# A change to a kernel

A Trainium2 kernel in raw Bass. Each change is traced through the code before it is run; then its result is given, and at the end why.

## The inputs

From the reference program:

~~~python
kernel_name = 'mk_conv_seq_d1_conv_nchw256_136b67'
_drawn_inputs = setup_inputs
def setup_inputs(seed: int = 0):
    np.random.seed(seed)
    _w = jnp.asarray
    def _rec_inputs():
        import jax
        import jax.numpy as jnp
        _gk = jax.random.key(seed)
        x = -0.0002928 + 1 * jax.random.normal(jax.random.fold_in(_gk, 1), (4, 256, 64, 64), jnp.float32)
        return x
    x = _rec_inputs()
    def _L0_conv_setup():
        import jax, jax.numpy as jnp
        import numpy as np
        B, C, H, W = (4, 256, 64, 64)
        CK = C // 8
        key = jax.random.key(seed)
        ks = jax.random.split(key, 9)
        s = 0.02
        return {'x': jax.random.normal(ks[0], (B, C, H, W), dtype=jnp.float32), 'Wq': jax.random.normal(ks[1], (CK, C), dtype=jnp.float32) * s, 'bq': jnp.zeros((CK,), dtype=jnp.float32), 'Wk': jax.random.normal(ks[2], (CK, C), dtype=jnp.float32) * s, 'bk': jnp.zeros((CK,), dtype=jnp.float32), 'Wv': jax.random.normal(ks[3], (C, C), dtype=jnp.float32) * s, 'bv': jnp.zeros((C,), dtype=jnp.float32), 'gamma': jnp.asarray(0.01, dtype=jnp.float32), 'Wf': jax.random.normal(ks[4], (C, 2 * C), dtype=jnp.float32) * s, 'bf': jnp.zeros((C,), dtype=jnp.float32)}
    _L0_conv_all = _L0_conv_setup()
    _L0_conv_in = {k: v for k, v in _L0_conv_all.items() if k in ('Wq', 'bq', 'Wk', 'bk', 'Wv', 'bv', 'gamma', 'Wf', 'bf', )}
    del _L0_conv_all
    return {
        "x": x,
        "L0_conv_Wq": _L0_conv_in["Wq"],
        "L0_conv_bq": _L0_conv_in["bq"],
        "L0_conv_Wk": _L0_conv_in["Wk"],
        "L0_conv_bk": _L0_conv_in["bk"],
        "L0_conv_Wv": _L0_conv_in["Wv"],
        "L0_conv_bv": _L0_conv_in["bv"],
        "L0_conv_gamma": _L0_conv_in["gamma"],
        "L0_conv_Wf": _L0_conv_in["Wf"],
        "L0_conv_bf": _L0_conv_in["bf"],
    }
def setup_inputs(seed=0):
    import zlib
    import numpy as np
    out = dict(_drawn_inputs(seed))
    spreads = {'L0_conv_bq': (0.0, 2.0),
     'L0_conv_bk': (0.0, 2.0),
     'L0_conv_bv': (0.0, 2.0),
     'L0_conv_bf': (0.0, 0.1)}
    factors = {'L0_conv_Wq': 25.934, 'L0_conv_Wk': 25.584, 'L0_conv_Wv': 25.517}
    for name, (base, spread) in spreads.items():
        noise = np.random.default_rng([zlib.crc32(name.encode()), seed]).standard_normal(out[name].shape)
        drawn = base * np.exp(spread * noise) if base else spread * noise
        out[name] = jnp.asarray(drawn.astype(out[name].dtype))
    for name, factor in factors.items():
        out[name] = (out[name] * factor).astype(out[name].dtype)
    return out
~~~

## The kernel

This version passes the check below.

~~~python
import concourse.bass as bass
from concourse import mybir
from contextlib import ExitStack
F32 = mybir.dt.float32
F32R = mybir.dt.float32r
ALU = mybir.AluOpType
ACT = mybir.ActivationFunctionType
AX_X = mybir.AxisListType.X
P = 128
W = 512
def attention_conv(nc, x, wkqT, wv, wf1T, wf2T, vectors, out):
    IMAGES, C_IN, N = x.shape
    CK = wkqT.shape[1] // 2
    VECTORS = vectors.shape[1]
    KT = C_IN // P
    CHUNKS = N // W
    JT = N // P
    PAIRS = JT // 2
    QT = W // P
    JC = W // P
    MAXMM = QT * CHUNKS
    R3 = 3 * CK
    RM = R3 + 2
    SCALE = float(CK) ** -0.5
    LAST = CHUNKS - 1
    PB = 4
    FIN_SLOT = 11
    IP = 4
    assert C_IN == KT * P == 2 * P and R3 == 96 and CHUNKS == 8 and PAIRS == 16
    x_v = x.rearrange("b (k p) n -> b p k n", p=P)
    out_v = out.rearrange("b (k p) n -> b p k n", p=P)
    with ExitStack() as ctx:
        def sb(name, shape, dt):
            return ctx.enter_context(nc.sbuf_tensor(name, shape, dt))
        def sem(name):
            return ctx.enter_context(nc.semaphore(name))
        keys = sb("keys", [RM, N], F32R)
        queries = sb("queries", [RM, N], F32R)
        q_stat = sb("q_stat", [R3, W], F32R)
        val_hi = sb("val_hi", [P, JT, C_IN], F32R)
        val_lo = sb("val_lo", [P, JT, C_IN], F32R)
        conv = sb("conv", [P, KT, N], F32)
        xf = sb("xf", [P, 2, KT, W], F32)
        probs = sb("probs", [P, PB, 2, W], F32)
        hi = sb("hi", [P, 2, 2, W], F32R)
        lo = sb("lo", [P, 2, 2, W], F32R)
        acc = sb("acc", [P, 2, W], F32)
        acc_sum = sb("acc_sum", [P, W], F32)
        acc_hi = sb("acc_hi", [P, W], F32R)
        acc_lo = sb("acc_lo", [P, W], F32R)
        o_raw = sb("o_raw", [P, KT, W], F32)
        part_max = sb("part_max", [P, QT, CHUNKS], F32)
        cols = sb("cols", [P, QT, RM], F32R)
        inv_sum = sb("inv_sum", [P, W], F32)
        neg_max = sb("neg_max", [P, QT, 1], F32)
        wvf_hi = sb("wvf_hi", [P, KT, C_IN], F32R)
        wvf_lo = sb("wvf_lo", [P, KT, C_IN], F32R)
        wf2_hi = sb("wf2_hi", [P, KT, C_IN], F32R)
        wf2_lo = sb("wf2_lo", [P, KT, C_IN], F32R)
        wkq_hi = sb("wkq_hi", [P, KT, 4, CK], F32R)
        wkq_lo = sb("wkq_lo", [P, KT, 4, CK], F32R)
        kq = sb("kq", [P, W], F32R)
        place_k = sb("place_k", [P, R3], F32R)
        place_q = sb("place_q", [P, R3], F32R)
        ident = sb("ident", [P, P], F32R)
        ones = sb("ones", [P, P], F32R)
        vec = sb("vec", [P, VECTORS], F32)
        bv_c, bf_c, gam = vec[:, 0:KT], vec[:, KT:2 * KT], vec[:, 2 * KT:2 * KT + 1]
        bkq = vec[:, 2 * KT + 1:2 * KT + 2]
        bias = sb("bias", [P, KT], F32)
        raw = conv[:, 0, :]
        wv_raw = raw[:, 0:512].rearrange("p (k n) -> p k n", k=KT)
        wf1_raw = raw[:, 512:1024].rearrange("p (k n) -> p k n", k=KT)
        wf2_raw = raw[:, 1024:1536].rearrange("p (k n) -> p k n", k=KT)
        wkq_raw = raw[:, 1536:1536 + KT * 2 * CK].rearrange("p (k n) -> p k n", k=KT)
        id_raw = raw[:, 1792:1920]
        ps_s = ctx.enter_context(nc.psum_tensor("ps_s", [P, 4, W], F32))
        ps_m = ctx.enter_context(nc.psum_tensor("ps_m", [P, 2, W], F32))
        ps_o = ctx.enter_context(nc.psum_tensor("ps_o", [P, KT, W], F32))
        wkq_loaded, wvf_loaded, wf2_loaded = sem("wkq_loaded"), sem("wvf_loaded"), sem("wf2_loaded")
        vec_loaded = sem("vec_loaded")
        id_zeroed = sem("id_zeroed")
        id_made = sem("id_made")
        wkq_hi_done, wf2_hi_done = sem("wkq_hi_done"), sem("wf2_hi_done")
        wkq_split, wf2_split = sem("wkq_split"), sem("wf2_split")
        w_split = sem("w_split")
        wvf_ready = sem("wvf_ready")
        wvf_hi_done = sem("wvf_hi_done")
        consts_done = sem("consts_done")
        x_loaded = [sem(f"x_loaded{i}") for i in range(2)]
        x_hi_done = sem("x_hi_done")
        x_split = sem("x_split")
        kq_ready, kq_hi_done, kq_split = sem("kq_ready"), sem("kq_hi_done"), sem("kq_split")
        k_placed, q_placed, k_out, q_out = sem("k_placed"), sem("q_placed"), sem("k_out"), sem("q_out")
        conv_ready, conv_done = sem("conv_ready"), sem("conv_done")
        v_ready, v_hi_done, v_free = sem("v_ready"), sem("v_hi_done"), sem("v_free")
        q_stat_ready = sem("q_stat_ready")
        m_ready, m_free = sem("m_ready"), sem("m_free")
        neg_max_done, cols_hi_done, cols_ready = sem("neg_max_done"), sem("cols_hi_done"), sem("cols_ready")
        rows_ready, max_rows_copied = sem("rows_ready"), sem("max_rows_copied")
        s_ready, probs_done, exp_done = sem("s_ready"), sem("probs_done"), sem("exp_done")
        p_hi_done, p_lo_done, pv_done = sem("p_hi_done"), sem("p_lo_done"), sem("pv_done")
        acc_done, acc_folded = sem("acc_done"), sem("acc_folded")
        acc_hi_done, acc_lo_done = sem("acc_hi_done"), sem("acc_lo_done")
        sums0_ready = sem("sums0_ready")
        sums_ready, inv_done, last_sums_copied = sem("sums_ready"), sem("inv_done"), sem("last_sums_copied")
        o_copied0, o_copied1, o_raw_free = sem("o_copied0"), sem("o_copied1"), sem("o_raw_free")
        o_scaled, finished = sem("o_scaled"), sem("finished")
        stored = [sem(f"stored{i}") for i in range(CHUNKS)]
        def span(n):
            return bass.ds(n * W, W)
        def snap(eng, value):
            return value if isinstance(value, int) else eng.snap(value)
        def images(eng, project, attend, finish_last):
            def project_image(b, first):
                project(b, 0, 0, None if first else 0, False)
                project(b, 0, 1, None if first else 1, False)
                with eng.Fori(1, CHUNKS // 2 - 1) as c2:
                    project(b, c2, 0, None, False)
                    project(b, c2, 1, None, False)
                project(b, CHUNKS // 2 - 1, 0, None, False)
                project(b, CHUNKS // 2 - 1, 1, None, True)
            def attend_image(b, last_image):
                attend(b, 0, True, False, last_image)
                with eng.Fori(1, LAST) as n:
                    attend(b, n, False, False, last_image)
                attend(b, LAST, False, True, last_image)
            project_image(0, True)
            with eng.Fori(0, IMAGES - 1) as b:
                attend_image(b, False)
                project_image(b + 1, False)
            attend_image(IMAGES - 1, True)
            finish_last(IMAGES * CHUNKS)
        block = ctx.enter_context(nc.Block())
        @block.sync
        def _(sp):
            def load(b, c):
                sp.dma_start(xf[:, c % 2], x_v[bass.ds(b, 1), :, :, c * W:(c + 1) * W].rearrange(
                    "b p k n -> p (b k) n")).then_inc(x_loaded[c % 2], 16)
            def store(b, n):
                sp.wait_ge(finished, b * CHUNKS + (n + 2))
                sp.dma_start(out_v[bass.ds(b, 1), :, :, n * W:(n + 1) * W].rearrange("b p k n -> p (b k) n"),
                             conv[:, :, n * W:(n + 1) * W]).then_inc(stored[n], 16)
            for c in range(CHUNKS):
                if c >= 2:
                    sp.wait_ge(x_split, c - 1)
                load(0, c)
                if c == 0:
                    sp.dma_start(vec[:], vectors).then_inc(vec_loaded, 16)
            with sp.Fori(0, IMAGES - 1) as b:
                stores = {0: (0, 1), 2: range(2, LAST), LAST: (LAST,)}
                for c in range(CHUNKS):
                    for n in stores.get(c, ()):
                        store(b, n)
                    sp.wait_ge(x_split, b * CHUNKS + (CHUNKS + c - 1))
                    sp.wait_ge(stored[c], b * 16 + 16)
                    load(b + 1, c)
            for n in range(CHUNKS):
                store(IMAGES - 1, n)
            for n in range(CHUNKS):
                sp.wait_ge(stored[n], 16 * IMAGES)
        @block.tensor
        def _(pe):
            def fold_weights():
                pe.wait_ge(wvf_loaded, 32)
                pe.wait_ge(vec_loaded, 16)
                for ct in range(KT):
                    for k in range(KT):
                        nc.tensor.matmul(ps_o[:, ct, 0:C_IN], wv_raw[:, k, ct * P:(ct + 1) * P], wf1_raw[:, k, :],
                                         start=(k == 0), stop=(k == KT - 1))
                for ot in range(KT):
                    for k in range(KT):
                        last = nc.tensor.matmul(ps_m[:, ot, 0:1], wf1_raw[:, k, ot * P:(ot + 1) * P], bv_c[:, k:k + 1],
                                                start=(k == 0), stop=(k == KT - 1))
                last.then_inc(wvf_ready, 1)
            def product3(dst, a_hi, a_lo, b_hi, b_lo, halfway=None):
                terms = [(a, b, k) for k in range(KT) for a, b in ((a_hi, b_hi), (a_hi, b_lo), (a_lo, b_hi))]
                for i, (a, b, k) in enumerate(terms):
                    if i == len(terms) // 2 and halfway:
                        halfway()
                    last = nc.tensor.matmul(dst, a(k), b(k), start=(i == 0), stop=(i == len(terms) - 1))
                return last
            def max_scores(B, k):
                i, c = k % QT, k // QT
                pe.wait_ge(m_free, B * MAXMM + k + 1)
                nc.tensor.matmul(ps_m[:, k % 2], q_stat[:, i * P:(i + 1) * P], keys[0:R3, c * W:(c + 1) * W],
                                 start=True, stop=True).then_inc(m_ready, 1)
            def project(b, c2, p, finishing, last_chunk):
                c = c2 * 2 + p
                C = snap(pe, b * CHUNKS + c)
                xh = lambda k: hi[:, p, k, :]
                xl = lambda k: lo[:, p, k, :]
                def project_kq():
                    product3(ps_s[:, 0], lambda k: wkq_hi[:, k], lambda k: wkq_lo[:, k], xh, xl).then_inc(kq_ready, 1)
                def place_kq():
                    pe.wait_ge(kq_split, C + 1)
                    nc.tensor.matmul(ps_s[0:R3, 0], place_k[:], kq[:], start=True, stop=True).then_inc(k_placed, 1)
                    nc.tensor.matmul(ps_s[0:R3, 1], place_q[:], kq[:], start=True, stop=True).then_inc(q_placed, 1)
                def convolve(ot, halfway=None):
                    product3(ps_s[:, 2 + ot], lambda k: wf2_hi[:, k, ot * P:(ot + 1) * P],
                             lambda k: wf2_lo[:, k, ot * P:(ot + 1) * P], xh, xl, halfway).then_inc(conv_ready, 1)
                def project_values(j):
                    if j % 2 == 0:
                        pe.wait_ge(v_free, C * 2 + (j // 2 + 1))
                    last = product3(ps_o[:, j // 2, (j % 2) * C_IN:(j % 2 + 1) * C_IN],
                                    lambda k: hi[:, p, k, j * P:(j + 1) * P], lambda k: lo[:, p, k, j * P:(j + 1) * P],
                                    lambda k: wvf_hi[:, k], lambda k: wvf_lo[:, k])
                    if j % 2:
                        last.then_inc(v_ready, 1)
                def max_scores_0(j):
                    if j == 0:
                        pe.wait_ge(k_out, C + 1)
                        pe.wait_ge(q_stat_ready, b * (CHUNKS + 1) + 1)
                    pe.wait_ge(m_free, b * (CHUNKS * MAXMM) + (c * QT + (j + 1)))
                    nc.tensor.matmul(ps_m[:, j % 2], q_stat[:, j * P:(j + 1) * P], keys[0:R3, span(c)],
                                     start=True, stop=True).then_inc(m_ready, 1)
                pe.wait_ge(x_split, C + 1)
                if last_chunk:
                    project_kq()
                    convolve(0)
                    convolve(1, place_kq)
                    max_scores_0(0)
                    max_scores_0(1)
                    project_values(0)
                    max_scores_0(2)
                    max_scores_0(3)
                    project_values(1)
                    project_values(2)
                    turn_columns(b * CHUNKS)
                    project_values(3)
                    pe.wait_ge(q_out, C + 1)
                    pe.wait_ge(max_rows_copied, b * CHUNKS + 1)
                    scores(0, 0)
                    pe.wait_ge(conv_done, C * 2 + 2)
                    scores(0, 1)
                    return
                very_first = isinstance(C, int) and C == 0
                if very_first:
                    pe.wait_ge(wkq_split, 1)
                project_kq()
                if very_first:
                    fold_weights()
                    pe.wait_ge(wf2_split, 1)
                convolve(0)
                if finishing == 0:
                    sum_probs(b * CHUNKS)
                convolve(1, place_kq)
                if very_first:
                    pe.wait_ge(w_split, 1)
                if finishing == 0:
                    pe.wait_ge(o_copied0, b * CHUNKS)
                    pe.wait_ge(o_copied1, b * CHUNKS)
                for j in range(JC):
                    project_values(j)
                    if j == JC - 1:
                        pe.wait_ge(q_out, C + 1)
                        pe.wait_ge(conv_done, C * 2 + 2)
                    if j == 1 and finishing == 0:
                        pe.wait_ge(last_sums_copied, b)
                    max_scores_0(j)
            def turn_columns(B):
                pe.wait_ge(cols_ready, B + 1)
                for i in range(QT):
                    last = nc.tensor.matmul(ps_m[0:RM, 0, i * P:(i + 1) * P], cols[:, i, :], ident[:],
                                            start=True, stop=True)
                last.then_inc(rows_ready, 1)
            def sum_probs(B):
                pe.wait_ge(acc_lo_done, B)
                nc.tensor.matmul(ps_m[:, 1], ones[:], acc_hi[:], start=True, stop=False)
                nc.tensor.matmul(ps_m[:, 1], ones[:], acc_lo[:], start=False, stop=True).then_inc(sums_ready, 1)
            def scores(n, t):
                for h in range(2):
                    j = 2 * t + h
                    last = nc.tensor.matmul(ps_s[:, 2 * (t % 2) + h], keys[:, j * P:(j + 1) * P], queries[:, span(n)],
                                            start=True, stop=True)
                last.then_inc(s_ready, 1)
            def attend(b, n, first, last_block, last_image):
                B = snap(pe, b * CHUNKS + n)
                for t in range(PAIRS):
                    if not first and t == FIN_SLOT:
                        if not last_block:
                            pe.wait_ge(m_free, B * MAXMM + (2 * MAXMM + 2))
                        sum_probs(B)
                    if t == FIN_SLOT + 1 and not last_block:
                        turn_columns(B + 1)
                    if not first and t == FIN_SLOT + 4:
                        pe.wait_ge(inv_done, B * IP)
                    lead = {c: [(v, hi, h, c) for h in range(2) for v in (val_hi, val_lo)] for c in range(KT)}
                    trail = {c: [(val_hi, lo, h, c) for h in range(2)] for c in range(KT)}
                    if t < PAIRS - 1:
                        terms = lead[0] + lead[1] + trail[0] + trail[1]
                    else:
                        terms = lead[0] + trail[0] + lead[1] + trail[1]
                    after_lead = max(i for i, term in enumerate(terms) if term[1] is hi) + 1
                    if t == 0 and not last_block:
                        pe.wait_ge(q_stat_ready, b * (CHUNKS + 1) + (n + 2))
                        max_scores(B + 1, 0)
                        max_scores(B + 1, 1)
                    pe.wait_ge(p_hi_done, B * PAIRS + (t + 1))
                    if t == 0 and first:
                        pe.wait_ge(v_free, b * (2 * CHUNKS) + (2 * CHUNKS + 2))
                    elif t == 0:
                        pe.wait_ge(o_copied0, B)
                    for i, (v, p, h, c) in enumerate(terms):
                        if p is lo and terms[i - 1][1] is hi:
                            pe.wait_ge(p_lo_done, B * PAIRS + (t + 1))
                        if i == after_lead:
                            if t < PAIRS - 2:
                                scores(n, t + 2)
                            elif not last_block:
                                if t == PAIRS - 2:
                                    pe.wait_ge(max_rows_copied, B + 2)
                                scores(n + 1, t + 2 - PAIRS)
                        if t == 0 and i == len(lead[0]) and not first:
                            pe.wait_ge(o_copied1, B)
                        last = nc.tensor.matmul(ps_o[:, c], v[:, 2 * t + h, c * P:(c + 1) * P], p[:, t % 2, h, :],
                                                start=(t == 0 and i in (0, len(lead[0]))),
                                                stop=(t == PAIRS - 1 and i in (5, 11)))
                        if t == PAIRS - 1 and i == 5:
                            last.then_inc(sums0_ready, 1)
                        if i == len(terms) - 1:
                            last.then_inc(pv_done, 1)
                        k = 3 * t + i // 4
                        if not last_block and i % 4 == 1 and k < MAXMM and k > 1:
                            max_scores(B + 1, k)
            def finish_last(B):
                sum_probs(B)
            images(pe, project, attend, finish_last)
        @block.scalar
        def _(act):
            act.dma_start(wkq_raw, wkqT.rearrange("(k p) n -> p k n", p=P)).then_inc(wkq_loaded, 16)
            act.dma_start(wv_raw, wv.rearrange("(k p) n -> p k n", p=P)).then_inc(wvf_loaded, 16)
            act.dma_start(wf1_raw, wf1T.rearrange("(k p) n -> p k n", p=P)).then_inc(wvf_loaded, 16)
            act.dma_start(wf2_raw, wf2T.rearrange("(k p) n -> p k n", p=P)).then_inc(wf2_loaded, 16)
            act.wait_ge(id_made, 1)
            nc.scalar.activation(inv_sum[:, 0:1], id_raw[:, 0:1], ACT.Exp)
            act.wait_ge(wkq_loaded, 16)
            nc.scalar.activation(wkq_hi[:].rearrange("p k (r u) c -> p k r (u c)", r=2),
                                 wkq_raw.unsqueeze(2).broadcast_to((P, KT, 2, 2 * CK)), ACT.Copy).then_inc(wkq_hi_done, 1)
            def split_x(C, p, k, reused):
                act.wait_ge(x_loaded[p], k * 16)
                if reused:
                    act.wait_ge(v_ready, C * 2 - 2)
                nc.scalar.activation(hi[:, p], xf[:, p], ACT.Copy).then_inc(x_hi_done, 1)
            def project(b, c2, p, finishing, last_chunk):
                c = c2 * 2 + p
                C = snap(act, b * CHUNKS + c)
                if isinstance(C, int) and C == 0:
                    split_x(0, 0, 1, False)
                    act.wait_ge(wf2_loaded, 16)
                    nc.scalar.activation(wf2_hi[:], wf2_raw, ACT.Copy).then_inc(wf2_hi_done, 1)
                if finishing == 0:
                    split_acc(b * CHUNKS)
                act.wait_ge(kq_ready, C + 1)
                if isinstance(C, int) and C == 0:
                    act.wait_ge(vec_loaded, 16)
                nc.scalar.activation(kq[:], ps_s[:, 0], ACT.Identity, bias=bkq).then_inc(kq_hi_done, 1)
                if isinstance(C, int) and C == 0:
                    act.wait_ge(wvf_ready, 1)
                    nc.scalar.activation(wvf_hi[:], ps_o[:, :, 0:C_IN], ACT.Copy).then_inc(wvf_hi_done, 1)
                    act.wait_ge(w_split, 1)
                def keys_out():
                    act.wait_ge(k_placed, C + 1)
                    nc.scalar.activation(keys[0:R3, span(c)], ps_s[0:R3, 0], ACT.Copy).then_inc(k_out, 1)
                def conv_out(ot):
                    act.wait_ge(conv_ready, C * 2 + (ot + 1))
                    nc.scalar.activation(conv[:, ot, span(c)], ps_s[:, 2 + ot], ACT.Identity,
                                         bias=bias[:, ot:ot + 1]).then_inc(conv_done, 1)
                if finishing == 0:
                    act.wait_ge(sums_ready, b * CHUNKS)
                    nc.scalar.activation(inv_sum[:], ps_m[:, 1], ACT.Copy).then_inc(last_sums_copied, 1)
                if last_chunk:
                    conv_out(0)
                    keys_out()
                    conv_out(1)
                else:
                    if finishing == 0:
                        act.wait_ge(pv_done, b * (CHUNKS * PAIRS))
                    split_x(C + 1, 1 - p, b * (CHUNKS // 2) + (c2 + p) + 1, not (isinstance(c, int) and c == 0))
                    conv_out(0)
                    keys_out()
                    conv_out(1)
                for h in range(2):
                    act.wait_ge(v_ready, C * 2 + (h + 1))
                    nc.scalar.activation(val_hi[:, bass.ds(c * JC + 2 * h, 2), :],
                                         ps_o[:, h].rearrange("p (j c) -> p j c", j=2), ACT.Copy).then_inc(v_hi_done, 1)
                if last_chunk:
                    B = b * CHUNKS
                    act.wait_ge(s_ready, B * PAIRS + 1)
                    nc.scalar.activation(hi[:, 0], ps_s[:, 0:2], ACT.Exp, scale=SCALE).then_inc(p_hi_done, 1)
                    nc.scalar.activation(probs[:, 0], ps_s[:, 0:2], ACT.Exp, scale=SCALE).then_inc(probs_done, 1)
                    act.sem_inc(exp_done, 1)
                    exp(b * CHUNKS, 1, None)
            def exp(B, t, pool_count):
                banks = ps_s[:, 2 * (t % 2):2 * (t % 2) + 2]
                act.wait_ge(s_ready, B * PAIRS + (t + 1))
                nc.scalar.activation(hi[:, t % 2], banks, ACT.Exp, scale=SCALE).then_inc(p_hi_done, 1)
                if pool_count is not None:
                    act.wait_ge(acc_done, pool_count)
                nc.scalar.activation(probs[:, t % PB], banks, ACT.Exp, scale=SCALE).then_inc(probs_done, 1)
                nc.scalar.activation(banks, banks, ACT.Exp, scale=SCALE).then_inc(exp_done, 1)
            def added(B, t):
                return B * (PAIRS - 1) + max(t, 1)
            def copy_sums(B):
                act.wait_ge(sums0_ready, B)
                act.wait_ge(finished, B)
                nc.scalar.activation(o_raw[:, 0], ps_o[:, 0], ACT.Identity, scale=gam).then_inc(o_copied0, 1)
            def split_acc(B):
                act.wait_ge(acc_folded, B)
                nc.scalar.activation(acc_hi[:], acc_sum[:], ACT.Copy).then_inc(acc_hi_done, 1)
            def attend(b, n, first, last_block, last_image):
                B = snap(act, b * CHUNKS + n)
                for t in range(PAIRS):
                    if t == 2 and not first:
                        split_acc(B)
                    if t == PAIRS - 1:
                        if last_block and not last_image:
                            act.wait_ge(pv_done, B * PAIRS + (PAIRS - 1))
                            split_x(B + 1, 0, b * (CHUNKS // 2) + (CHUNKS // 2 + 1), False)
                        copy_sums(B + 1)
                    ahead = t + 2
                    if ahead < PB:
                        exp(B, ahead, None if first else B * (PAIRS - 1) + (ahead + 1 - PB))
                    elif ahead < PAIRS:
                        exp(B, ahead, added(B, ahead - PB))
                    elif not last_block:
                        exp(B + 1, ahead - PAIRS, added(B, ahead - PB))
            images(act, project, attend, split_acc)
        @block.vector
        def _(dve):
            dve.wait_ge(wkq_hi_done, 1)
            nc.vector.tensor_tensor(wkq_lo[:].rearrange("p k (r u) c -> p k r (u c)", r=2),
                                    wkq_raw.unsqueeze(2).broadcast_to((P, KT, 2, 2 * CK)),
                                    wkq_hi[:].bitcast(F32).rearrange("p k (r u) c -> p k r (u c)", r=2),
                                    ALU.subtract).then_inc(wkq_split, 1)
            def setup_constants():
                dve.wait_ge(id_made, 1)
                nc.vector.tensor_copy(ident[:], id_raw)
                for g, (from_k, from_q) in enumerate([(0, 1), (0, 3), (2, 1)]):
                    s = slice(g * CK, (g + 1) * CK)
                    nc.vector.tensor_copy(place_k[:, s], id_raw[:, from_k * CK:(from_k + 1) * CK])
                    nc.vector.tensor_copy(place_q[:, s], id_raw[:, from_q * CK:(from_q + 1) * CK])
                nc.vector.memset(ones[:].bitcast(F32), 1.0)
                nc.vector.memset(cols[:].bitcast(F32), 0.0)
                nc.vector.memset(keys[R3:RM, :].bitcast(F32), 1.0)
            def setup_wf2():
                dve.wait_ge(wf2_hi_done, 1)
                nc.vector.tensor_tensor(wf2_lo[:], wf2_raw, wf2_hi[:].bitcast(F32), ALU.subtract).then_inc(wf2_split, 1)
            def setup_values():
                dve.wait_ge(wvf_hi_done, 1)
                nc.vector.tensor_tensor(wvf_lo[:], ps_o[:, :, 0:C_IN], wvf_hi[:].bitcast(F32), ALU.subtract)
                nc.vector.scalar_tensor_tensor(bias[:], ps_m[:, :, 0], gam, bf_c, ALU.mult, ALU.add).then_inc(w_split, 1)
            dve.sem_inc(v_free, 2)
            dve.sem_inc(m_free, 2)
            def split_x(C, p):
                dve.wait_ge(x_hi_done, C + 1)
                nc.vector.tensor_tensor(lo[:, p], xf[:, p], hi[:, p].bitcast(F32), ALU.subtract).then_inc(x_split, 1)
            def chunk_max(B, i, c):
                dve.wait_ge(m_ready, B * MAXMM + (c * QT + (i + 1)))
                nc.vector.reduce_max(part_max[:, i, bass.ds(c, 1)], ps_m[:, i % 2], AX_X).then_inc(m_free, 1)
            def project(b, c2, p, finishing, last_chunk):
                c = c2 * 2 + p
                C = snap(dve, b * CHUNKS + c)
                def kq_lo():
                    dve.wait_ge(kq_hi_done, C + 1)
                    tail = kq[2 * CK:4 * CK]
                    nc.vector.scalar_tensor_tensor(tail, ps_s[2 * CK:4 * CK, 0], bkq[2 * CK:4 * CK], tail.bitcast(F32),
                                                   ALU.add, ALU.subtract).then_inc(kq_split, 1)
                def queries_out():
                    dve.wait_ge(q_placed, C + 1)
                    nc.vector.tensor_copy(queries[0:R3, span(c)], ps_s[0:R3, 1]).then_inc(q_out, 1)
                def values_lo(h):
                    dve.wait_ge(v_hi_done, C * 2 + (h + 1))
                    split_v(c, h)
                if last_chunk:
                    kq_lo()
                    queries_out()
                    chunk_max(b * CHUNKS, 0, c)
                    chunk_max(b * CHUNKS, 1, c)
                    chunk_max(b * CHUNKS, 2, c)
                    chunk_max(b * CHUNKS, 3, c)
                    max_columns(b * CHUNKS)
                    values_lo(0)
                    copy_max_rows(b * CHUNKS, 0)
                    set_q_stat(1)
                    values_lo(1)
                    dve.wait_ge(probs_done, b * CHUNKS * PAIRS + 1)
                    nc.vector.tensor_tensor(lo[:, 0], probs[:, 0], hi[:, 0].bitcast(F32), ALU.subtract).then_inc(p_lo_done, 1)
                    return
                if isinstance(C, int) and C == 0:
                    split_x(0, 0)
                    setup_wf2()
                    setup_constants()
                if finishing == 0:
                    copy_sums(b * CHUNKS)
                    split_acc(b * CHUNKS)
                kq_lo()
                if isinstance(C, int) and C == 0:
                    setup_values()
                queries_out()
                if isinstance(c, int) and c == 0:
                    dve.wait_ge(q_out, C + 1)
                    set_q_stat(0)
                split_x(C + 1, 1 - p)
                chunk_max(b * CHUNKS, 0, c)
                chunk_max(b * CHUNKS, 1, c)
                if finishing is not None:
                    invert_copied_sums(b, 2 * finishing)
                values_lo(0)
                chunk_max(b * CHUNKS, 2, c)
                if finishing is not None:
                    invert_copied_sums(b, 2 * finishing + 1)
                chunk_max(b * CHUNKS, 3, c)
                values_lo(1)
            def split_v(c, h):
                j2 = bass.ds(c * JC + 2 * h, 2)
                nc.vector.tensor_tensor(val_lo[:, j2, :], ps_o[:, h].rearrange("p (j c) -> p j c", j=2),
                                        val_hi[:, j2, :].bitcast(F32), ALU.subtract).then_inc(v_free, 1)
            def split_p(B, t):
                dve.wait_ge(exp_done, B * PAIRS + (t + 1))
                nc.vector.tensor_tensor(lo[:, t % 2], ps_s[:, 2 * (t % 2):2 * (t % 2) + 2],
                                        hi[:, t % 2].bitcast(F32), ALU.subtract).then_inc(p_lo_done, 1)
            def split_acc(B):
                dve.wait_ge(acc_hi_done, B)
                nc.vector.tensor_tensor(acc_lo[:], acc_sum[:], acc_hi[:].bitcast(F32), ALU.subtract).then_inc(acc_lo_done, 1)
            def set_q_stat(n):
                nc.vector.tensor_copy(q_stat[:], queries[0:R3, span(n)].bitcast(F32)).then_inc(q_stat_ready, 1)
            def max_columns(B):
                dve.wait_ge(m_free, B * MAXMM + (MAXMM + 2))
                nc.vector.tensor_reduce(neg_max[:], part_max[:], AX_X, ALU.max, negate=True).then_inc(neg_max_done, 1)
                dve.wait_ge(neg_max_done, B + 1)
                nc.vector.tensor_copy(cols[:, :, R3:R3 + 1], neg_max[:]).then_inc(cols_hi_done, 1)
                dve.wait_ge(cols_hi_done, B + 1)
                nc.vector.tensor_tensor(cols[:, :, R3 + 1:R3 + 2], neg_max[:], cols[:, :, R3:R3 + 1].bitcast(F32),
                                        ALU.subtract).then_inc(cols_ready, 1)
            def invert_copied_sums(b, i):
                dve.wait_ge(last_sums_copied, b)
                s = slice(i * (W // IP), (i + 1) * (W // IP))
                nc.vector.reciprocal(inv_sum[:, s], inv_sum[:, s]).then_inc(inv_done, 1)
            def invert_sums(B, parts):
                dve.wait_ge(sums_ready, B)
                for i in parts:
                    s = slice(i * (W // IP), (i + 1) * (W // IP))
                    nc.vector.reciprocal(inv_sum[:, s], ps_m[:, 1, s]).then_inc(inv_done, 1)
            def copy_max_rows(B, n):
                dve.wait_ge(rows_ready, B + 1)
                nc.vector.tensor_copy(queries[R3:RM, span(n)], ps_m[R3:RM, 0]).then_inc(max_rows_copied, 1)
            def scale_sums(B):
                dve.wait_ge(o_copied0, B)
                dve.wait_ge(o_copied1, B)
                dve.wait_ge(inv_done, B * IP)
                nc.vector.tensor_tensor(o_raw[:], o_raw[:], inv_sum[:].unsqueeze(1).broadcast_to((P, KT, W)),
                                        ALU.mult).then_inc(o_scaled, 1)
            def copy_sums(B):
                dve.wait_ge(pv_done, B * PAIRS)
                dve.wait_ge(finished, B)
                nc.vector.tensor_scalar(o_raw[:, 1], ps_o[:, 1], gam, None, ALU.mult).then_inc(o_copied1, 1)
            def attend(b, n, first, last_block, last_image):
                B = snap(dve, b * CHUNKS + n)
                for t in range(PAIRS):
                    if t == 0 and not first:
                        copy_sums(B)
                    if t == FIN_SLOT and not last_block:
                        max_columns(B + 1)
                    if t == FIN_SLOT and not first:
                        invert_sums(B, range(0, 2))
                    if t == FIN_SLOT + 1 and not last_block:
                        copy_max_rows(B + 1, n + 1)
                    if t == FIN_SLOT + 1 and not first:
                        invert_sums(B, range(2, 3))
                    if t == FIN_SLOT + 2 and not first:
                        invert_sums(B, range(3, 4))
                        scale_sums(B)
                    if t == PAIRS - 1 and not last_block:
                        set_q_stat((n + 2) % CHUNKS)
                    ks = [k for k in (3 * t, 3 * t + 1, 3 * t + 2) if k < MAXMM and not last_block]
                    for k in ks[:2]:
                        chunk_max(B + 1, k % QT, k // QT)
                    if t < PAIRS - 1 or not last_block:
                        if t > 0 or not first:
                            dve.wait_ge(pv_done, B * PAIRS + t)
                        split_p(B, t + 1)
                    for k in ks[2:]:
                        chunk_max(B + 1, k % QT, k // QT)
                    if t == 2 and not first:
                        split_acc(B)
                    if t == PAIRS - 1 and last_block and not last_image:
                        split_x(B + 1, 0)
            def finish_last(B):
                copy_sums(B)
                split_acc(B)
                invert_sums(B, range(IP))
                scale_sums(B)
                dve.wait_ge(o_scaled, B)
                dve.wait_ge(finished, B)
                nc.vector.tensor_tensor(conv[:, :, span(LAST)], conv[:, :, span(LAST)], o_raw[:],
                                        ALU.add).then_inc(finished, 1)
            images(dve, project, attend, finish_last)
        @block.gpsimd
        def _(pool):
            nc.gpsimd.memset(id_raw, 0.0).then_inc(id_zeroed, 1)
            pool.wait_ge(id_zeroed, 1)
            nc.gpsimd.affine_select(out=id_raw, in_=id_raw, compare_op=ALU.not_equal, fill=1.0, base=0,
                                    pattern=[[-1, P]], channel_multiplier=1).then_inc(id_made, 1)
            pool.sem_inc(finished, 1)
            def add(B, t):
                pool.wait_ge(probs_done, B * PAIRS + (t + 1))
                if t == 1:
                    nc.gpsimd.tensor_tensor(acc[:], probs[:, 0], probs[:, 1], ALU.add).then_inc(acc_done, 1)
                else:
                    pool.wait_ge(acc_done, B * (PAIRS - 1) + (t - 1))
                    nc.gpsimd.tensor_tensor(acc[:], acc[:], probs[:, t % PB], ALU.add).then_inc(acc_done, 1)
            def finish(B, n):
                pool.wait_ge(o_scaled, B)
                nc.gpsimd.tensor_tensor(conv[:, :, span(n)], conv[:, :, span(n)], o_raw[:], ALU.add).then_inc(finished, 1)
            def project(b, c2, p, finishing, last_chunk):
                if finishing == 0:
                    B = b * CHUNKS
                    pool.wait_ge(o_copied0, B)
                    pool.wait_ge(o_copied1, B)
                    pool.wait_ge(inv_done, B * IP)
                    nc.gpsimd.tensor_tensor(o_raw[:], o_raw[:], inv_sum[:].unsqueeze(1).broadcast_to((P, KT, W)),
                                            ALU.mult).then_inc(o_scaled, 1)
                    finish(B, LAST)
            def attend(b, n, first, last_block, last_image):
                B = snap(pool, b * CHUNKS + n)
                if first:
                    add(B, 1)
                for t in range(PAIRS):
                    if t == FIN_SLOT + 2 and not first:
                        finish(B, n - 1)
                    if t == PAIRS - 2:
                        pool.wait_ge(acc_done, B * (PAIRS - 1) + (PAIRS - 1))
                        nc.gpsimd.tensor_tensor(acc_sum[:], acc[:, 0], acc[:, 1], ALU.add).then_inc(acc_folded, 1)
                    if t < PAIRS - 2:
                        add(B, t + 2)
                    elif not last_block and t == PAIRS - 1:
                        pool.wait_ge(acc_folded, B + 1)
                        add(B + 1, 1)
            images(pool, project, attend, lambda B: None)
def kernel(**inputs):
    import numpy as np
    import concourse.bacc as bacc
    from concourse.bass_utils import run_bass_kernel_spmd
    x = np.asarray(inputs["x"])
    images, c, h, w = x.shape
    arg = {name.removeprefix("L0_conv_"): np.asarray(a) for name, a in inputs.items()}
    vectors = np.zeros((P, 2 * (c // P) + 2), np.float32)
    vectors[:, 0:c // P] = arg["bv"].reshape(-1, P).T
    vectors[:, c // P:2 * (c // P)] = arg["bf"].reshape(-1, P).T
    vectors[:, -2] = arg["gamma"]
    vectors[:, -1] = np.concatenate([arg["bk"], arg["bq"], arg["bk"], arg["bq"]])
    arrays = {
        "x": x.reshape(images, c, h * w),
        "wkqT": np.concatenate([arg["Wk"], arg["Wq"]]).T,
        "wv": arg["Wv"],
        "wf1T": arg["Wf"][:, :c].T, "wf2T": arg["Wf"][:, c:].T,
        "vectors": vectors,
    }
    arrays = {name: np.ascontiguousarray(a) for name, a in arrays.items()}
    nc = bacc.Bacc("TRN2", target_bir_lowering=False, num_devices=1)
    args = [nc.dram_tensor(name, a.shape, mybir.dt.from_np(a.dtype), kind="ExternalInput").ap()
            for name, a in arrays.items()]
    out = nc.dram_tensor("out", (images, c, h * w), F32, kind="ExternalOutput").ap()
    attention_conv(nc, *args, out)
    result = run_bass_kernel_spmd(nc, [arrays], core_ids=[0])
    return result.results[0]["out"].reshape(images, c, h, w)
~~~

## The check

Each version is built for the chip and then run in the instruction-level simulator with its race detector on. The run must end, and the outputs must be finite and agree with the reference within bounds. A version can fail by a data race, a semaphore race, a deadlock, NaN or inf, wrong values, a read of memory that it has not written, or a refusal by the build. The simulator fills memory that was never written with NaN and refuses most reads of bytes that still belong to an earlier tile.

## Change 1, to the kernel above

~~~diff
--- before.py
+++ after.py
@@ -147,6 +147,9 @@
                 load(0, c)
                 if c == 0:
                     sp.dma_start(vec[:], vectors).then_inc(vec_loaded, 16)
+                    sp.dma_start(wf2_raw, wf2T.rearrange("(k p) n -> p k n", p=P)).then_inc(wf2_loaded, 16)
+                    sp.dma_start(wv_raw, wv.rearrange("(k p) n -> p k n", p=P)).then_inc(wvf_loaded, 16)
+                    sp.dma_start(wf1_raw, wf1T.rearrange("(k p) n -> p k n", p=P)).then_inc(wvf_loaded, 16)
             with sp.Fori(0, IMAGES - 1) as b:
                 stores = {0: (0, 1), 2: range(2, LAST), LAST: (LAST,)}
                 for c in range(CHUNKS):
@@ -247,6 +250,7 @@
                 convolve(1, place_kq)
                 if very_first:
                     pe.wait_ge(w_split, 1)
+                    pe.wait_ge(consts_done, 1)
                 if finishing == 0:
                     pe.wait_ge(o_copied0, b * CHUNKS)
                     pe.wait_ge(o_copied1, b * CHUNKS)
@@ -329,9 +333,6 @@
         @block.scalar
         def _(act):
             act.dma_start(wkq_raw, wkqT.rearrange("(k p) n -> p k n", p=P)).then_inc(wkq_loaded, 16)
-            act.dma_start(wv_raw, wv.rearrange("(k p) n -> p k n", p=P)).then_inc(wvf_loaded, 16)
-            act.dma_start(wf1_raw, wf1T.rearrange("(k p) n -> p k n", p=P)).then_inc(wvf_loaded, 16)
-            act.dma_start(wf2_raw, wf2T.rearrange("(k p) n -> p k n", p=P)).then_inc(wf2_loaded, 16)
             act.wait_ge(id_made, 1)
             nc.scalar.activation(inv_sum[:, 0:1], id_raw[:, 0:1], ACT.Exp)
             act.wait_ge(wkq_loaded, 16)
@@ -362,6 +363,9 @@
                 def keys_out():
                     act.wait_ge(k_placed, C + 1)
                     nc.scalar.activation(keys[0:R3, span(c)], ps_s[0:R3, 0], ACT.Copy).then_inc(k_out, 1)
+                def queries_out():
+                    act.wait_ge(q_placed, C + 1)
+                    nc.scalar.activation(queries[0:R3, span(c)], ps_s[0:R3, 1], ACT.Copy).then_inc(q_out, 1)
                 def conv_out(ot):
                     act.wait_ge(conv_ready, C * 2 + (ot + 1))
                     nc.scalar.activation(conv[:, ot, span(c)], ps_s[:, 2 + ot], ACT.Identity,
@@ -372,6 +376,7 @@
                 if last_chunk:
                     conv_out(0)
                     keys_out()
+                    queries_out()
                     conv_out(1)
                 else:
                     if finishing == 0:
@@ -379,6 +384,7 @@
                     split_x(C + 1, 1 - p, b * (CHUNKS // 2) + (c2 + p) + 1, not (isinstance(c, int) and c == 0))
                     conv_out(0)
                     keys_out()
+                    queries_out()
                     conv_out(1)
                 for h in range(2):
                     act.wait_ge(v_ready, C * 2 + (h + 1))
@@ -440,9 +446,6 @@
                     s = slice(g * CK, (g + 1) * CK)
                     nc.vector.tensor_copy(place_k[:, s], id_raw[:, from_k * CK:(from_k + 1) * CK])
                     nc.vector.tensor_copy(place_q[:, s], id_raw[:, from_q * CK:(from_q + 1) * CK])
-                nc.vector.memset(ones[:].bitcast(F32), 1.0)
-                nc.vector.memset(cols[:].bitcast(F32), 0.0)
-                nc.vector.memset(keys[R3:RM, :].bitcast(F32), 1.0)
             def setup_wf2():
                 dve.wait_ge(wf2_hi_done, 1)
                 nc.vector.tensor_tensor(wf2_lo[:], wf2_raw, wf2_hi[:].bitcast(F32), ALU.subtract).then_inc(wf2_split, 1)
@@ -466,15 +469,11 @@
                     tail = kq[2 * CK:4 * CK]
                     nc.vector.scalar_tensor_tensor(tail, ps_s[2 * CK:4 * CK, 0], bkq[2 * CK:4 * CK], tail.bitcast(F32),
                                                    ALU.add, ALU.subtract).then_inc(kq_split, 1)
-                def queries_out():
-                    dve.wait_ge(q_placed, C + 1)
-                    nc.vector.tensor_copy(queries[0:R3, span(c)], ps_s[0:R3, 1]).then_inc(q_out, 1)
                 def values_lo(h):
                     dve.wait_ge(v_hi_done, C * 2 + (h + 1))
                     split_v(c, h)
                 if last_chunk:
                     kq_lo()
-                    queries_out()
                     chunk_max(b * CHUNKS, 0, c)
                     chunk_max(b * CHUNKS, 1, c)
                     chunk_max(b * CHUNKS, 2, c)
@@ -497,7 +496,6 @@
                 kq_lo()
                 if isinstance(C, int) and C == 0:
                     setup_values()
-                queries_out()
                 if isinstance(c, int) and c == 0:
                     dve.wait_ge(q_out, C + 1)
                     set_q_stat(0)
@@ -602,6 +600,9 @@
             pool.wait_ge(id_zeroed, 1)
             nc.gpsimd.affine_select(out=id_raw, in_=id_raw, compare_op=ALU.not_equal, fill=1.0, base=0,
                                     pattern=[[-1, P]], channel_multiplier=1).then_inc(id_made, 1)
+            nc.gpsimd.memset(cols[:].bitcast(F32), 0.0)
+            nc.gpsimd.memset(ones[:].bitcast(F32), 1.0)
+            nc.gpsimd.memset(keys[R3:RM, :].bitcast(F32), 1.0).then_inc(consts_done, 1)
             pool.sem_inc(finished, 1)
             def add(B, t):
                 pool.wait_ge(probs_done, B * PAIRS + (t + 1))
~~~

### Trace

1. The hunks, in order.
- SP: the loads of `wf2_raw`, `wv_raw`, `wf1_raw` are issued after the `vec` load; semaphores `wf2_loaded`, `wvf_loaded`.
- PE: `pe.wait_ge(consts_done, 1)` after `w_split` at C = 0.
- ACT: the three weight loads are removed; `wkq_raw` stays.
- ACT: new `queries_out`, `ps_s[0:R3, 1]` to `queries[0:96, span(c)]`, waits `q_placed`, increments `q_out`; called after `keys_out` in both branches.
- DVE: memsets of `ones`, `cols`, `keys[96:98]` removed; `queries_out` and both calls removed, with the wait `dve.wait_ge(q_placed, C + 1)`.
- POOL: the three memsets added; the last increments `consts_done`.

2. Weight loads on SP. They stand at c = 0, before any SP wait, so they cannot block. Two DMAs share `wvf_loaded`; the only wait is `pe.wait_ge(wvf_loaded, 32)`, the full count of both. `wf2_loaded` has one DMA and a wait for 16. Destinations are `raw` columns 0:512, 512:1024, 1024:1536, disjoint from `wkq_raw` (1536:1664) and `id_raw` (1792:1920). The first overwrite of `raw` is `conv_out(0)` at C = 0 on ACT, after `act.wait_ge(w_split, 1)`, which follows `wvf_ready` and the earlier `wf2_loaded` wait on ACT. All are plain fp32 copies without a cast, legal on SP.

3. POOL memsets, legality and counts. All targets are SBUF. `keys[96:98]` starts at partition 96, a quadrant start. `consts_done` had no user before: one increment, one wait for 1. The three memsets and `affine_select` touch four different regions, so the lack of a barrier between Q7 cores creates no dependency among them.

4. Are `cols` and `ones` covered? Only the third memset carries `then_inc(consts_done, 1)`. The Trainium skill, "GPSIMD Engine Reference", states that an instruction completes only when all eight cores are done with it, that idle cores also answer, and that each core starts the next instruction after finishing its share of the previous one. It also warns that consecutive Pool instructions are no barrier between cores; that concerns a Pool reader, and none exists here. So completion of the third memset means every core has passed its share of the first two. Whether the detector credits the earlier two to that increment, the Trainium skill does not say; this remains the open risk. Readers: `ones` in `sum_probs` (first at B = 1), `keys[96:98]` in `scores(0, 0)` at C = 7, `cols` in `turn_columns(0)` at C = 7 and, on DVE, in `max_columns(0)`. Those on PE are after `pe.wait_ge(consts_done, 1)`. The DVE write `cols[:, :, R3:R3 + 1]` in `max_columns(0)`, and the read of it there, follow `chunk_max`, which waits `m_ready`; the first `max_scores_0(0)` is issued after the new wait. A further Pool increment, `acc_done`, comes too late to matter for `cols`. `place_kq` runs before the new wait but reads only `place_k`, `place_q`, `kq`. ACT's `keys_out` writes partitions 0:96, disjoint from 96:98.

5. Removed DVE memsets. They carried no wait or increment. `setup_constants` keeps `dve.wait_ge(id_made, 1)`, and its copies still precede `kq_lo`, whose `kq_split` gates `place_kq`.

6. New ACT copy, operand and bank. Source PSUM fp32, destination F32R SBUF, 96 partitions from 0, the form `keys_out` has one line above. Bank 1 of `ps_s` is written by the `place_q` matmul, and `act.wait_ge(q_placed, C + 1)` follows its completion: 1 at C = 0, 4 at C = 3, 32 at C = 31. Meanwhile PE writes bank 3 (`convolve(1)`), `ps_o` and `ps_m`; DVE reads bank 0 only in `kq_lo`. No second engine is on bank 1. The next write of bank 1 is `place_kq` of C + 1, after `pe.wait_ge(q_out, C + 1)` at j = 3; in the last chunk it is `scores(0, 0)`, after the same wait. `q_out` now has ACT as its only source, one per chunk.

7. Readers of `queries[0:96]`. `set_q_stat(0)` at c = 0 sits behind `dve.wait_ge(q_out, C + 1)`. `set_q_stat(1)` in the last chunk reads span 1, written at c = 1; DVE no longer has it in its own queue. The chain: ACT `q_out` = 8b + 2, PE waits it at j = 3 of chunk 1, later `max_scores_0` increments `m_ready`, DVE's `chunk_max` waits it. At c = 7, `max_scores_0(0)` follows PE's waits `q_out >= 8b + 7` (spans 0 to 6). Span 7 is covered by `pe.wait_ge(q_out, C + 1)` before `scores(0, 0)`. DVE reads span 7 in `set_q_stat((5 + 2) % 8)` in attend n = 5, after `pv_done` waits that follow it. Every read has a chain, through PE or, for `set_q_stat(0)` at c = 0, by DVE's own `q_out` wait.

8. Overwrite by the next image. At C = 8, ACT writes span 0. Its last readers are `scores(0, ·)` and `set_q_stat((6 + 2) % 8)` = `set_q_stat(0)` on DVE at n = 6, t = 15. ACT waits `q_placed >= 9`; PE issued that matmul after `pe.wait_ge(kq_split, 9)`, incremented by DVE's `kq_lo` a whole attend block after that copy. Span 1, read by `set_q_stat(1)` at C = 7, and spans 2 to 7, read at n = 0 to 5, are earlier still. Span 7's readers `scores(7, ·)` precede the `place_q` matmul of C = 15 on PE. The Trainium skill, "TensorE: Matmul & The Clock Gate", states that matmuls start and end in program order, which puts those reads before `q_placed` = 16.

9. The removed `dve.wait_ge(q_placed, C + 1)`: what else did it order? It told DVE that `place_k` and `place_q` matmuls were done, hence `kq` read and bank 0 written. DVE's next `kq_lo` (C + 1) waits `kq_hi_done >= C + 2`, after ACT's `kq_ready` wait, after PE's later matmuls. `split_x(C + 1, 1 - p)` writes `lo[:, 1 - p]`, last read by chunk C − 1's matmuls; it waits `x_hi_done >= C + 2`, and ACT's `split_x` waits `v_ready >= 2(C + 1) − 2` = 2C, the end of chunk C − 1's `project_values(3)`. For c = 0 of a later image `reused` is False, but `act.wait_ge(pv_done, b * 128)` precedes it, and DVE waits `q_out` there too. In the last chunk the next DVE instruction is `chunk_max`, with its own `m_ready` wait.

10. Cycles? C = 0: DVE waits `q_out >= 1` before `split_x(1, 1)`. ACT reaches `queries_out` after `w_split` (DVE `setup_values`, issued before that wait), `split_x(1)` (needs `x_loaded[1]` only), `conv_out(0)`, `keys_out`; `q_placed` needs `kq_split` = 1 from `kq_lo`, also earlier. PE's `consts_done` needs POOL only. C = 8: ACT first needs `sums_ready >= 8` (`acc_lo_done` from DVE `split_acc(8)`, before `kq_lo`), `pv_done >= 128`, and `x_loaded[1]` for chunk 9. That load waits `x_split >= 8` and `stored[1]`, after `finished >= 3`, all met during attend. Middle chunk: ACT runs `keys_out`, `queries_out`, `conv_out(1)`, then waits `v_ready`; PE waits `q_out` and `conv_done` only at j = 3, and none of the three copies needs anything PE issues after `convolve(1)`. Last chunk: the same three precede the `v_ready` waits, and of these `max_scores_0(0)` needs only `k_out`. The graph stays acyclic.

11. Values. The ACT Copy writes `queries` as F32R, as the DVE copy did, from the same PSUM data; `q_stat` is copied from it. The constants are unchanged.

12. Weighing. No fault certain on any schedule was found. The riskiest new accesses are the Pool memsets of `cols` and `ones`, which carry no increment of their own; they are closed by `pe.wait_ge(consts_done, 1)` together with per-core order on POOL. If the detector did not accept that, a data race would be reported. Second comes DVE's read of ACT-written `queries`, closed by the `q_out` waits on PE and DVE. The forecast is a pass.

Verdict before the run: it passes the check (chance of passing: 80 in 100).

### Result

The version failed with a data race.

~~~text
RaceCondition: Serialization hazard (Pool instruction with Q7 core 6 writing SBUF partitions 96-111 then Pool instruction with Q7 core 0 writing SBUF partitions 96-111): the earlier instruction is Pool instruction #9 and engine Pool is only synchronized with Pool instructions through #5 when the current instruction issues; two Q7 cores both reading, or both writing, the same 16 SBUF partitions at the same time can corrupt data and hang the Pool engine (seen on trn2 hardware). Make the Pool engine wait for the earlier instruction's completion before it issues the current one.
Earlier instruction:
I-6481 :  PL Memset out=[dt.float32@ones_set:[[128, 128], [1, 128]]] mode=Const constant=1065353216 
Current instruction:
I-6482 :  PL Memset out=[dt.float32@keys_set+393216:[[4096, 2], [1, 4096]]] mode=Const constant=1065353216  update:S[consts_done]++1
~~~

## Trying a fix

The message pairs two Pool memsets: the earlier, #9, fills `ones` and has core 6 write partitions 96-111; the current one fills `keys[R3:RM, :]` and has core 0 write in that group. Cores are counted from the operand's start partition. `ones` starts at 0, so 96 belongs to core 6 (96 / 16); `keys[R3:RM, :]` starts at 96, so its two rows belong to core 0. Core 0 may finish its share of `ones` and start on `keys` while core 6 still writes. Pool is synchronized only through #5. Moving the `keys` memset to `nc.gpsimd` set this off. One repair is to make Pool wait for the completion of `ones` before `keys`; placing `keys` first would only reverse the pair. Later Pool adds follow `probs_done`, behind PE's wait.

~~~diff
--- before.py
+++ after.py
@@ -251,5 +251,5 @@
                 if very_first:
                     pe.wait_ge(w_split, 1)
-                    pe.wait_ge(consts_done, 1)
+                    pe.wait_ge(consts_done, 2)
                 if finishing == 0:
                     pe.wait_ge(o_copied0, b * CHUNKS)
@@ -602,5 +602,6 @@
                                     pattern=[[-1, P]], channel_multiplier=1).then_inc(id_made, 1)
             nc.gpsimd.memset(cols[:].bitcast(F32), 0.0)
-            nc.gpsimd.memset(ones[:].bitcast(F32), 1.0)
+            nc.gpsimd.memset(ones[:].bitcast(F32), 1.0).then_inc(consts_done, 1)
+            pool.wait_ge(consts_done, 1)
             nc.gpsimd.memset(keys[R3:RM, :].bitcast(F32), 1.0).then_inc(consts_done, 1)
             pool.sem_inc(finished, 1)
~~~

The wait holds `keys` until every core has completed `ones`, and with it the earlier `cols` and `affine_select` shares. The second increment of `consts_done` is ordered after Pool's wait for 1, and PE's wait for 2 counts both, so neither count races. Pool waits only on its own earlier instruction, so no cycle arises. The remaining risks are the detector's credit for `cols`, which has no increment, and a fault in the moved `queries_out` that the first one hid; both look small. Chance of passing: 88 in 100.

The patched version passed the check.

The run confirms that one wait between the `ones` and `keys` memsets is enough for the detector, and the check found no further fault behind the first; the patched version was not run on a chip. The patch cures the fault. It gives up the overlap of those two memsets across the Q7 cores and keeps every part of change 1. Returning only the `keys` memset to VectorE, with its increment of `consts_done` moved to the `ones` memset, would also separate the pair; that was not run.

## Why change 1 failed

Two Q7 cores must not both write, or both read, one group of 16 partitions at once, even in different tensors. The rule comes from the message, which reports corruption and Pool hangs seen on trn2.

In the starting kernel all three memsets ran on VectorE, so no Q7 core took part in them; Pool's own `memset` and `affine_select` of `id_raw` both start at partition 0 and have a wait between them.

The trace in hindsight. Step 3 went wrong: "touch four different regions, so the lack of a barrier between Q7 cores creates no dependency among them." It tested bytes, not partition groups. Step 4 set the barrier warning aside: "that concerns a Pool reader, and none exists here." That is what that warning covers, but the message extends the hazard to two writers.

The code showed the odd case: `keys[R3:RM, :]` covers 2 partitions from a start other than 0, directly behind two memsets over all 128, with no `pool.wait_ge` between. Step 3 saw the start of 96 and checked only legality; which core serves it was never asked.

Step 12's risk, `cols` and `ones` without an increment of their own, is not what the message reports. In the patched version `ones` has one and `cols` still has none, and the run accepted `cols` behind the increments of the later memsets. Whether `ones` would have passed without its own was not run. Steps 6 to 9 concern lines the patch leaves alone, and the simulator accepted them.

To carry over. When two GpSimd compute instructions start at different partitions (here 0 and 96), ask which core serves each group of 16 partitions that both touch. If the cores differ and both instructions read or both write the group, check that a wait that covers the earlier one's completion, or an explicit drain, stands between them, in whichever order they come and even if the tensors are disjoint.
